# A change to a kernel

A Trainium2 kernel in raw Bass. Each change is traced through the code before it is run; then its result is given, and at the end why.

## The inputs

The reference program's inputs, by name, type and shape:

~~~text
x: float32 [32, 56, 128]
ctx_768: float32 [32, 1500, 96]
g_xattn: float32 [1]
g_ffn: float32 [1]
L0_xattn_Wq: float32 [128, 128]
L0_xattn_bq: float32 [128]
L0_xattn_Wk: float32 [96, 128]
L0_xattn_bk: float32 [128]
L0_xattn_Wv: float32 [96, 128]
L0_xattn_bv: float32 [128]
L0_xattn_Wo: float32 [128, 128]
L0_xattn_bo: float32 [128]
L0_ffn_Wg: float32 [128, 8]
L0_ffn_bg: float32 [8]
L0_ffn_W1: float32 [8, 128, 512]
L0_ffn_b1: float32 [8, 512]
L0_ffn_W2: float32 [8, 512, 128]
L0_ffn_b2: float32 [8, 128]
~~~

## The kernel

This version passes the check below. Parts that the changes do not touch are left out, as marked.

~~~python
from contextlib import ExitStack
import concourse.bass as bass
from concourse import mybir
F32 = mybir.dt.float32
F32R = mybir.dt.float32r
ALU = mybir.AluOpType
ACT = mybir.ActivationFunctionType
AX_X = mybir.AxisListType.X
P = 128
def gated_xattn_moe(nc, x, ctx, g_xattn, g_ffn, Wq, bq, Wk, bk, Wv, bv, Wo, bo,
                    Wg, bg, W1, b1, W2, b2, out):
    B, NQ, D = x.shape
    _, NK, KD = ctx.shape
    HEADS = 16
    HD = D // HEADS
    SCALE = float(HD) ** -0.5
    LN_EPS, GATE_EPS = 1e-5, 1e-12
    KT = 12
    KP = NK // KT
    HQ = HEADS * NQ
    HALF = HQ // 2
    SIDE = P // 2
    CR = KD + 1
    GT = 4
    NG = KT // GT
    CK = GT * KP
    MT = HQ // P
    MN = MT * NG
    PAIRS = HEADS // 2
    PQ = 2 * NQ
    VW = 32
    J, R = 4, 2
    TOK = B * NQ
    TT = TOK // P
    NE, HID = W1.shape[0], W1.shape[2]
    SL = HID // P
    NU = NE * SL
    CH = TOK // HALF
# ... lines 39 to 45 stand in the diff
            return stack.enter_context(nc.sbuf_tensor(name, shape, dt))
        def psum(name, shape):
            return stack.enter_context(nc.psum_tensor(name, shape, F32))
        def sem(name):
            return stack.enter_context(nc.semaphore(name))
        x1_dram = nc.dram_tensor("x1_scratch", [TOK, D], F32, kind="Internal").ap()
        scores_ps = psum("scores_ps", [P, 2, 2, 512])
        prep_ps = psum("prep_ps", [P, 2, 512])
        pv_ps = psum("pv_ps", [P, 512])
        misc_ps = psum("misc_ps", [P, 512])
        ident = sb("ident", [P, P])
# ... lines 57 to 64 left out
        wo = sb("wo", [P, D])
        gate_in = sb("gate_in", [P, 2])
        gate_tanh = sb("gate_tanh", [P, 2])
        bo_b = sb("bo_b", [NQ, D])
        bo_gated = sb("bo_gated", [NQ, D])
        wg = sb("wg", [P, NE])
# ... lines 71 to 83 stand in the diff
        ctxT = sb("ctxT", [CR, KT, KP])
        key_h = sb("key_h", [P, KT, KP], F32R)
        key_l = sb("key_l", [P, KT, KP], F32R)
        maxT = sb("maxT", [MT, P], F32R)
        keys = sb("keys", [P, 2, 2, 2, KT, KP], F32R)
# ... lines 89 to 95 left out
        val_all = sb("val_all", [P, 2, KT, PAIRS, VW])
# ... lines 97 to 100 left out
        x1 = [sb(f"x1_{k}", [NQ, D]) for k in range(2)]
# ... lines 102 to 107 left out
        xn2 = sb("xn2", [NQ, D])
# ... lines 109 to 112 left out
        heads = sb("heads", [NQ, D])
        headsT = sb("headsT", [P, NQ])
# ... lines 115 to 123 stand in the diff
        lmax = sb("lmax", [P, TT])
        lexp = sb("lexp", [P, TT, NE])
# ... lines 126 to 139 stand in the diff
        x1_loaded = sem("x1_loaded")
# ... lines 141 to 144 left out
        tanh_ready = sem("tanh_ready")
# ... lines 146 to 152 stand in the diff
        ln_rstd = [sem(f"ln{n}_rstd") for n in (1, 2)]
        ln_done = [sem(f"ln{n}_done") for n in (1, 2)]
        xn_transposed = sem("xn_transposed")
        xnT_copied = sem("xnT_copied")
# ... lines 157 to 172 left out
        maxT_ready = sem("maxT_ready")
# ... lines 174 to 176 left out
        scored = sem("scored")
        exp_done = sem("exp_done")
        pv_done = sem("pv_done")
        acc_copied = sem("acc_copied")
        acc_transposed = sem("acc_transposed")
        den_ready = sem("den_ready")
        heads_ready = sem("heads_ready")
# ... lines 184 to 187 left out
        x1_ready = sem("x1_ready")
# ... lines 189 to 196 stand in the diff
        gates_transposed = sem("gates_transposed")
# ... lines 198 to 207 stand in the diff
        x1_b = x1_dram.rearrange("(b q) d -> b q d", q=NQ)
# ... lines 209 to 227 left out
        def _(sp):
            sp.dma_start(x_res[0][:], x[0]).then_inc(x_res_loaded[0], 16)
            sp.dma_start(nat[0][:, :, 0:KD], ctx_v[0]).then_inc(nat_loaded[0], 16)
            sp.wait_ge(early_loaded, EARLY_LOADS * 16)
            sp.wait_ge(nat_loaded[0], 16)
            sp.dma_start(x_res[1][:], x[1]).then_inc(x_res_loaded[1], 16)
            sp.dma_start(nat[1][:, :, 0:KD], ctx_v[1]).then_inc(nat_loaded[1], 16)
            for dst, src in ((gate_in[:, 0:1], row(g_xattn).to_broadcast([P, 1])),
# ... lines 236 to 243 stand in the diff
                sp.dma_start(nat[k][:, :, 0:KD], ctx_v[b]).then_inc(nat_loaded[k], 16)
            def copy_keys(b, k):
                sp.wait_ge(k_l_ready, NG * b + NG)
                if not (isinstance(b, int) and b < 2):
                    sp.wait_ge(scored, KT * b - KT)
                halves = (slice(0, SIDE), slice(SIDE, P))
# ... lines 250 to 272 left out
            def main(b, k, ahead, more):
                c, m = b + 1, 1 - k
                if more:
                    load_ctx(b + 3, m)
                if ahead >= 1:
                    copy_keys(c, m)
                if not is_first(b):
                    store(b - 1, m)
                if more:
# ... lines 282 to 300 stand in the diff
            for n in range(4):
                sp.wait_ge(y_ready, n + 1)
                tiles = slice(4 * n, min(4 * n + 4, TT))
                sp.dma_start(out_tok[:, tiles], tok[:, tiles]).then_inc(out_stored, 16)
            sp.wait_ge(out_stored, 64)
        @block.gpsimd
        def _(pool):
# ... lines 308 to 370 left out
            for n, rows in ((0, slice(SIDE, P)), (1, slice(0, SIDE))):
# ... lines 372 to 375 left out
                nc.gpsimd.memset(val[k][:, :, :, HD * 2:VW], 1.0).then_inc(ones_ready, 1)
# ... lines 377 to 387 stand in the diff
                    residual_bias(b + 1, 1 - k, is_first(b))
# ... lines 389 to 402 stand in the diff
                             (wk_rows[0:KD, :], Wk), (wk_rows[KD:CR, :], row(bk)),
                             (wv_rows[0:KD, :], Wv), (wv_rows[KD:CR, :], row(bv))):
                act.dma_start(dst, src).then_inc(early_loaded, 16)
# ... lines 406 to 436 left out
            def finish_acc(b):
                act.wait_ge(pv_done, KT * b + KT)
                nc.scalar.activation(acc[:].rearrange("p r a q -> p (r a q)"), pv_ps[:, 0:R * PQ],
                                     ACT.Copy).then_inc(acc_copied, 1)
            def finish_heads(b):
                act.wait_ge(heads_transposed, b + 1)
                nc.scalar.activation(headsT[:], misc_ps[:, 0:NQ], ACT.Copy).then_inc(headsT_copied, 1)
            def tokens_high(b):
                act.wait_ge(x2_transposed, b + 1)
                nc.scalar.activation(x2_h[:, bass.ds(b * NQ, NQ)], misc_ps[:, 0:NQ], ACT.Copy
                                     ).then_inc(x2_h_ready, 1)
# ... lines 448 to 457 left out
            act.wait_ge(late_loaded, LATE_LOADS * 16)
# ... lines 459 to 466 stand in the diff
            copy_max(0)
            copy_q(1)
            key_high(1, 2)
            def main(b, k, ahead):
                c, d, m, first = b + 1, b + 2, 1 - k, is_first(b)
                for t in range(KT):
                    act.wait_ge(scored, KT * b + t + 1)
                    if not (first and t < 2):
                        act.wait_ge(pv_done, KT * b + t - 1)
                    nc.scalar.activation(prob[t % 2][:].rearrange("p (n q) -> p n q", n=2),
                                         scores_ps[0:KP, t % 2, :, 0:HALF], ACT.Exp,
                                         scale=SCALE).then_inc(exp_done, 1)
# ... lines 479 to 494 left out
                    if ahead >= 2:
# ... lines 496 to 498 left out
                            copy_xnT(d)
# ... lines 500 to 521 stand in the diff
            def norm_stats(n, src, b):
                nc.vector.bn_stats(stats[n][:], src).then_inc(ln_stats[n], 1)
                dve.wait_ge(ln_stats[n], b + 1)
            def norm_var(n):
                nc.vector.bn_aggr(mean_var[n][:], stats[n][:]).then_inc(ln_var[n], 1)
            def norm_apply(n, dst, src, b):
                dve.wait_ge(ln_rstd[n], b + 1)
                nc.vector.tensor_scalar(dst, src, mean_var[n][:, 0:1], rstd[n][:], ALU.subtract, ALU.mult
                                        ).then_inc(ln_done[n], 1)
            def key_low(b, g):
                dve.wait_ge(k_h_ready, NG * b + g + 1)
                tiles = slice(GT * g, GT * g + GT)
# ... lines 534 to 549 left out
            def normalise(b):
                v = misc_ps[0:NQ, :].rearrange("q (r a j w) -> q r a j w", r=R, a=2, j=J)
                dve.wait_ge(acc_transposed, b + 1)
                nc.vector.reciprocal(den_inv[:].rearrange("q (n a) -> q n a", a=1),
                                     misc_ps[0:NQ, :].rearrange("q (n w) -> q n w", w=VW)[:, :, 2 * HD:2 * HD + 1]
                                     ).then_inc(den_ready, 1)
                dve.wait_ge(den_ready, b + 1)
                for a in range(2):
                    for r in range(R):
                        o = heads[:].rearrange("q (r j a d) -> q r a j d", r=R, j=J, a=2)[:, r, a]
                        d = den_inv[:].rearrange("q (r a j w) -> q r a j w", r=R, a=2, w=1)[:, r, a]
                        ins = nc.vector.tensor_tensor(o, v[:, r, a, :, HD * a:HD * a + HD],
                                                      d.to_broadcast([NQ, J, HD]), ALU.mult)
                ins.then_inc(heads_ready, 1)
            def residual(b, k):
                dve.wait_ge(projected, b + 1)
                dve.wait_ge(x_bo_ready, b + 1)
                nc.vector.scalar_tensor_tensor(out=x1[k][:], in0=misc_ps[0:NQ, 0:D], scalar=gate_tanh[0:NQ, 0:1],
                                               in1=x_bo[k][:], op0=ALU.mult, op1=ALU.add).then_inc(x1_ready, 1)
                dve.wait_ge(x1_ready, b + 1)
                norm_stats(1, x1[k][:], b)
            def tokens_low(b):
                dve.wait_ge(x2_h_ready, b + 1)
                cols = bass.ds(b * NQ, NQ)
                nc.vector.tensor_tensor(x2_l[:, cols], misc_ps[:, 0:NQ], x2_h[:, cols].bitcast(F32), ALU.subtract
                                        ).then_inc(x2_l_ready, 1)
# ... lines 576 to 599 left out
            nc.vector.tensor_scalar(bo_gated[:], bo_b[:], gate_tanh[0:NQ, 0:1], None, ALU.mult).then_inc(bo_ready, 1)
# ... lines 601 to 604 left out
            dve.wait_ge(late_loaded, LATE_LOADS * 16)
# ... lines 606 to 615 stand in the diff
                    if not first:
                        if t == 5:
                            residual(b - 1, m)
                            if ahead == 0:
# ... lines 620 to 625 stand in the diff
                        if ahead >= 1 and 1 <= t <= 7:
                            if t == 7 and n == 1 and ahead >= 2:
                                load_stats(d, k)
                            reduce_chunk(c, NG * (t - 1) + n)
                            if t == 5 and n == 0 and not first:
                                norm_var(1)
# ... lines 632 to 637 left out
                    if ahead >= 2:
                        if t == 8:
                            norm_apply(0, xn[:], x_res[k][:], d)
                        if t == 10:
                            key_low(d, 0)
                            key_low(d, 1)
# ... lines 644 to 706 stand in the diff
                w = min(4, TT - 4 * n)
                tiles = tok[:, 4 * n:4 * n + w, :].rearrange("p t d -> p (t d)")
                nc.vector.scalar_tensor_tensor(out=tiles, in0=scores_ps[:, n // 2, n % 2, 0:w * P],
                                               scalar=gate_tanh[:, 1:2], in1=tiles,
                                               op0=ALU.mult, op1=ALU.add).then_inc(y_ready, 1)
        @block.tensor
        def _(pe):
            mm = nc.tensor.matmul
# ... lines 715 to 789 left out
            def value_tile(b, k, t, first):
# ... lines 791 to 795 left out
                for r in range(R):
                    for j in range(J):
                        p = J * r + j
                        last = mm(pv_ps[VW * j:VW * j + VW, r * PQ:(r + 1) * PQ], val[k][:, t, p, :],
# ... lines 800 to 802 left out
            def transpose_acc(b):
                for r in range(R):
                    for a in range(2):
                        n = 2 * r + a
                        last = nc.tensor.transpose(misc_ps[0:NQ, n * P:(n + 1) * P], acc[:, r, a, :], ident[:])
                last.then_inc(acc_transposed, 1)
            def transpose_heads(b):
                nc.tensor.transpose(misc_ps[:, 0:NQ], heads[:], ident[0:NQ, 0:NQ]).then_inc(heads_transposed, 1)
# ... lines 811 to 816 stand in the diff
            pe.wait_ge(ones_ready, 2)
            ctx_transpose(0, 0, 0)
            ctx_transpose(0, 0, 1)
            pe.wait_ge(ln_done[0], 1)
# ... lines 821 to 827 left out
            for n in range(MN):
# ... lines 829 to 834 left out
                mm(scores_ps[:, (n % 4) // 2, n % 2, 0:CK],
                   q_h[0][:].rearrange("p h q -> p (h q)")[:, n // NG * P:(n // NG + 1) * P],
                   key_h[:, GT * g:GT * g + GT, :], start=True, stop=True).then_inc(max_scored, 1)
# ... lines 838 to 842 left out
                        ctx_transpose(1, 1, g)
# ... lines 844 to 850 stand in the diff
            project_keys(1, 1)
            transpose_xn(1)
            pe.wait_ge(xnT_copied, 3)
            pe.wait_ge(neg_max_ready, 1)
            max_row(0)
            pe.wait_ge(maxT_ready, 1)
# ... lines 857 to 859 left out
            def main(b, k, ahead):
                c, d, m, first = b + 1, b + 2, 1 - k, is_first(b)
                for t in range(KT):
# ... lines 863 to 873 left out
                    if not first:
                        if t == 2:
                            pe.wait_ge(acc_copied, b)
                            if ahead >= 1:
# ... lines 878 to 883 stand in the diff
                            pe.wait_ge(ln_done[1], b)
                            if ahead >= 1:
                                pe.wait_ge(val_copied, NG * c + NG)
                    if ahead == 1 and t == 8:
                        ready_for_max(b, first)
                    if ahead >= 2 and t == 10:
                        pe.wait_ge(ln_done[0], d + 1)
# ... lines 891 to 906 left out
                    if ahead >= 2:
# ... lines 908 to 916 left out
                        if t == 11:
                            project_q(d)
# ... lines 919 to 990 stand in the diff
                                               sumT[:, t * P:(t + 1) * P], ident[:])
                last.then_inc(y_transposed, 1)
# ... lines 993 to 1012 left out
~~~

## The check

Each version is built for the chip and then run in the instruction-level simulator with its race detector on. The run must end, and the outputs must be finite and agree with the reference within bounds. A version can fail by a data race, a semaphore race, a deadlock, NaN or inf, wrong values, a read of memory that it has not written, or a refusal by the build. The simulator fills memory that was never written with NaN and refuses most reads of bytes that still belong to an earlier tile.

## Change 1, to the kernel above

~~~diff
--- before.py
+++ after.py
@@ -39,7 +39,11 @@
     TOP = 2
     VALUE_STEPS = (0, 5, 6)
     GATE_STEPS = 19
-    EARLY_LOADS, LATE_LOADS = 6, 9
+    GATED = TT // 2
+    SLOTS = 4
+    LAG = 3
+    STAGES = 3
+    EARLY_LOADS, LATE_LOADS = 6, 8
     assert KT * KP == NK and MT * P == HQ and TT * P == TOK and CH * HALF == TOK and D == P
     with ExitStack() as stack:
         def sb(name, shape, dt=F32):
@@ -71,13 +75,10 @@
         wg_h = sb("wg_h", [P, NE], F32R)
         wg_l = sb("wg_l", [P, NE], F32R)
         bg_b = sb("bg_b", [P, NE])
-        w1 = sb("w1", [P, NE, HID])
-        b1_rows = sb("b1_rows", [NU, P])
-        b1_c = sb("b1_c", [P, NU])
-        w2 = sb("w2", [P, NU, D])
-        b2_r = sb("b2_r", [2 * NE, D])
-        b2_h = sb("b2_h", [2 * NE, D], F32R)
-        b2_l = sb("b2_l", [2 * NE, D], F32R)
+        w1_h = sb("w1_h", [P, NE, HID], F32R)
+        w1_l = sb("w1_l", [P, NE, HID], F32R)
+        b_rows = sb("b_rows", [NU + NE, P])
+        b_cols = sb("b_cols", [P, NU + NE])
         lower = sb("lower", [P, NE, NE])
         expert_pick = sb("expert_pick", [2 * NE, NE, P], F32R)
         nat = [sb(f"nat{k}", [KP, KT, CR]) for k in range(2)]
@@ -115,9 +116,19 @@
         x2_h = sb("x2_h", [P, TOK], F32R)
         x2_l = sb("x2_l", [P, TOK], F32R)
         keys_flat = keys[:].rearrange("p a b c t n -> p (a b c t n)")
-        w1_h = keys_flat[:, 0:NE * HID].rearrange("p (e h) -> p e h", e=NE)
-        w1_l = keys_flat[:, NE * HID:2 * NE * HID].rearrange("p (e h) -> p e h", e=NE)
+        w2_hl = keys_flat[:, 0:2 * NU * D].rearrange("p (e a s d) -> p e a s d", e=NE, a=2, s=SL)
+        w2_early = 2 * KT * KP * 2 // (2 * HID)
+        gelu_hl = keys_flat[:, 2 * NU * D:2 * NU * D + 2 * SLOTS * HALF]
+        gelu_h, gelu_l = (gelu_hl[:, n * SLOTS * HALF:(n + 1) * SLOTS * HALF].rearrange("p (s q) -> p s q", s=SLOTS)
+                          for n in range(2))
+        val0_flat = val_all[:, 0].rearrange("p t a d -> p (t a d)")
+        gelu = val0_flat[:, 0:SLOTS * HALF].rearrange("p (s q) -> p s q", s=SLOTS)
+        scaled_out = val0_flat[:, SLOTS * HALF:(SLOTS + 2) * HALF].rearrange("p (s q) -> p s q", s=2)
+        gate_rows = val_all[:, 1].rearrange("p t a d -> p (t a d)")[:, 0:2 * HALF].rearrange("p (s q) -> p s q", s=2)
+        gate_hl = val0_flat[:, (SLOTS + 2) * HALF:(SLOTS + 2) * HALF + TT * 2 * NE].bitcast(F32R) \
+            .rearrange("p (t e) -> p t e", t=TT)
         tok = sb("tok", [P, TT, D])
+        stage = tok[:].rearrange("p t d -> p (t d)")[:, 0:STAGES * HID].rearrange("p (n h) -> p n h", n=STAGES)
         sumT = sb("sumT", [P, TOK])
         gT2 = sb("gT2", [2 * NE, TOK], F32R)
         logit = sb("logit", [P, TT, NE])
@@ -126,14 +137,11 @@
         lsum = sb("lsum", [P, TT])
         gates = sb("gates", [P, TT, NE])
         rank = sb("rank", [P, TT, NE])
-        cmp_gt = sumT[:, 0:HALF * 2].rearrange("p (t n) -> p t n", t=TT)
-        cmp_eq = sumT[:, HALF * 2:].rearrange("p (t n) -> p t n", t=TT)
-        gate_hl = key_h[:].rearrange("p t n -> p (t n)")[:, 0:TT * 2 * NE].rearrange("p (t e) -> p t e", t=TT)
-        gelu, gated = (val_all[:, k].rearrange("p t a d -> p (t a d)")[:, 0:3 * HALF]
-                       .rearrange("p (n q) -> p n q", n=3) for k in range(2))
+        cmp_gt = sumT[:, HALF * 2:HALF * 3].rearrange("p (t n) -> p t n", t=GATED)
+        cmp_eq = sumT[:, HALF * 3:].rearrange("p (t n) -> p t n", t=GATED)
         early_loaded = sem("early_loaded")
         late_loaded = sem("late_loaded")
-        w_loaded = sem("w_loaded")
+        stage_loaded = [sem(f"stage_loaded{n}") for n in range(STAGES)]
         nat_loaded = [sem(f"nat_loaded{k}") for k in range(2)]
         x_res_loaded = [sem(f"x_res_loaded{k}") for k in range(2)]
         x1_stored = [sem(f"x1_stored{k}") for k in range(2)]
@@ -146,7 +154,7 @@
         weights_split = sem("weights_split")
         wq_ready = sem("wq_ready")
         bo_ready = sem("bo_ready")
-        b1_transposed = sem("b1_transposed")
+        b_transposed = sem("b_transposed")
         ln_stats = [sem(f"ln{n}_stats") for n in (1, 2)]
         ln_var = [sem(f"ln{n}_var") for n in (1, 2)]
         ln_eps = [sem(f"ln{n}_eps") for n in (1, 2)]
@@ -189,8 +197,8 @@
         x2_transposed = sem("x2_transposed")
         x2_h_ready = sem("x2_h_ready")
         x2_l_ready = sem("x2_l_ready")
-        w1_h_ready = sem("w1_h_ready")
-        w1_split = sem("w1_split")
+        w_h_ready = sem("w_h_ready")
+        w_split = sem("w_split")
         logits_done = sem("logits_done")
         gate_step = sem("gate_step")
         gate_exp = sem("gate_exp")
@@ -198,10 +206,13 @@
         gates_copied = sem("gates_copied")
         hidden_done = sem("hidden_done")
         gelu_done = sem("gelu_done")
+        gelu_h_ready = sem("gelu_h_ready")
+        gelu_l_ready = sem("gelu_l_ready")
         spread_done = sem("spread_done")
-        gated_done = sem("gated_done")
+        spread_copied = sem("spread_copied")
+        multiplied = sem("multiplied")
+        scaled = sem("scaled")
         summed = sem("summed")
-        sum_copied = sem("sum_copied")
         y_transposed = sem("y_transposed")
         y_ready = sem("y_ready")
         ctx_v = ctx.rearrange("b (p t) c -> b p t c", t=KT)
@@ -236,8 +247,7 @@
                              (gate_in[:, 1:2], row(g_ffn).to_broadcast([P, 1])),
                              (bo_b[:], row(bo).to_broadcast([NQ, D])),
                              (wo[:], Wo), (wg[:], Wg), (bg_b[:], row(bg).to_broadcast([P, NE])),
-                             (b1_rows[:], b1.rearrange("e (s p) -> (e s) p", p=P)),
-                             (b2_r[0:NE, :], b2), (b2_r[NE:2 * NE, :], b2)):
+                             (b_rows[0:NU, :], b1.rearrange("e (s p) -> (e s) p", p=P)), (b_rows[NU:, :], b2)):
                 sp.dma_start(dst, src).then_inc(late_loaded, 16)
             def load_ctx(b, k):
                 sp.wait_ge(ctx_transposed, NG * b - NG)
@@ -282,19 +292,36 @@
                     load_x(b + 3, m)
                 if ahead >= 1:
                     place_max(c, m)
+            def load_weights(i):
+                if i >= STAGES:
+                    sp.wait_ge(w_split, i - STAGES + 1)
+                src = W1[i:i + 1].rearrange("e d (s h) -> d (e s) h", s=SL) if i < NE else \
+                    W2[i - NE:i - NE + 1].rearrange("e (s p) d -> p (e s) d", p=P)
+                sp.dma_start(stage[:, i % STAGES].rearrange("p (s h) -> p s h", s=SL), src
+                             ).then_inc(stage_loaded[i % STAGES], 16)
             load_ctx(2, 0)
             copy_keys(0, 0)
             place_max(0, 0)
             load_x(2, 0)
             main(0, 0, 2, True)
-            sp.dma_start(w1[:], W1.rearrange("e d h -> d e h")).then_inc(w_loaded, 16)
-            sp.dma_start(w2[:], W2.rearrange("e (s p) d -> p (e s) d", p=P)).then_inc(w_loaded, 16)
+            for i in range(STAGES):
+                load_weights(i)
             with sp.Fori(0, (B - 4) // 2) as i:
                 main(2 * i + 1, 1, 2, True)
                 main(2 * i + 2, 0, 2, True)
-            for b in range(B - 3, B):
-                main(b, b % 2, min(2, B - 1 - b), False)
+            main(B - 3, 1, 2, False)
+            for i in range(3, 6):
+                load_weights(i)
+            main(B - 2, 0, 1, False)
+            for i in range(6, 9):
+                load_weights(i)
+            main(B - 1, 1, 0, False)
+            for i in range(9, 14):
+                load_weights(i)
             store(B - 1, 1)
+            for i in range(14, 2 * NE):
+                load_weights(i)
+            sp.wait_ge(w_split, 2 * NE)
             for k in range(2):
                 sp.wait_ge(x1_stored[k], 16 * (B // 2))
             sp.dma_start(tok[:], x1_tok).then_inc(x1_loaded, 16)
@@ -377,11 +404,23 @@
             pool.wait_ge(ones_ready, 8)
             pool.wait_ge(bo_ready, 1)
             residual_bias(0, 0, True)
+            def split_weights(i):
+                n = i % STAGES
+                high, low = (w1_h[:, i], w1_l[:, i]) if i < NE else \
+                    (w2_hl[:, i - NE, a].rearrange("p s d -> p (s d)") for a in range(2))
+                pool.wait_ge(stage_loaded[n], 16 * (i // STAGES + 1))
+                nc.gpsimd.tensor_copy(high, stage[:, n]).then_inc(w_h_ready, 1)
+                pool.wait_ge(w_h_ready, i + 1)
+                nc.gpsimd.tensor_tensor(out=low, in0=stage[:, n], in1=high.bitcast(F32),
+                                        op=ALU.subtract).then_inc(w_split, 1)
             def main(b, k, ahead):
                 if ahead >= 1:
                     if not is_first(b):
                         pool.wait_ge(scored, KT * b)
                     diagonals(b + 1, 1 - k)
+                if isinstance(b, int) and b >= B - 3:
+                    for e in (0, 1, 2) if b == B - 3 else (3, 4, 5) if b == B - 2 else (6, 7):
+                        split_weights(e)
                 if not is_first(b):
                     root(1, b)
                 if ahead >= 1:
@@ -389,14 +428,14 @@
                 if ahead >= 2:
                     root(0, b + 3)
             batches(pool, main)
+            pool.wait_ge(scored, KT * (B - 1))
+            for e in range(4):
+                split_weights(NE + e)
             root(1, B)
-            pool.wait_ge(scored, KT * B)
-            pool.wait_ge(w_loaded, 32)
-            for e in range(NE):
-                nc.gpsimd.tensor_copy(w1_h[:, e], w1[:, e]).then_inc(w1_h_ready, 1)
-                pool.wait_ge(w1_h_ready, e + 1)
-                nc.gpsimd.tensor_tensor(out=w1_l[:, e], in0=w1[:, e], in1=w1_h[:, e].bitcast(F32),
-                                        op=ALU.subtract).then_inc(w1_split, 1)
+            for e in range(4, NE):
+                if e == w2_early:
+                    pool.wait_ge(scored, KT * B)
+                split_weights(NE + e)
         @block.scalar
         def _(act):
             for dst, src in ((wq[:, 0, :], Wq), (bq_c[:, 0:1], column(bq)),
@@ -459,8 +498,8 @@
             nc.scalar.activation(gate_tanh[:], gate_in[:], ACT.Tanh).then_inc(tanh_ready, 1)
             for g in range(NG):
                 copy_ctx(1, g)
-            act.wait_ge(b1_transposed, 1)
-            nc.scalar.activation(b1_c[:], misc_ps[:, 0:NU], ACT.Copy).then_inc(xnT_copied, 1)
+            act.wait_ge(b_transposed, 1)
+            nc.scalar.activation(b_cols[:], misc_ps[:, 0:NU + NE], ACT.Copy).then_inc(xnT_copied, 1)
             key_high(1, 0)
             key_high(1, 1)
             copy_xnT(1)
@@ -500,22 +539,41 @@
                         if t == 11:
                             key_high(d, 2)
                             copy_q(d)
+                if ahead == 1:
+                    gate_exps(0)
+            def gate_exps(part):
+                act.wait_ge(gate_step, GATE_STEPS * part + 3)
+                tiles = slice(GATED * part, GATED * part + GATED)
+                nc.scalar.activation(lexp[:, tiles], logit[:, tiles], ACT.Exp).then_inc(gate_exp, 1)
             batches(act, main)
-            finish_acc(B - 1)
-            finish_heads(B - 1)
-            tokens_high(B - 1)
-            act.wait_ge(gate_step, 3)
-            nc.scalar.activation(lexp[:], logit[:], ACT.Exp).then_inc(gate_exp, 1)
-            with act.Fori(0, CH) as n:
+            def gelu_high(n, u):
+                act.wait_ge(gelu_done, NU * n + u + 1)
+                if not (isinstance(n, int) and NU * n + u < SLOTS):
+                    act.wait_ge(multiplied, NU * n + u + 1 - SLOTS)
+                nc.scalar.activation(gelu_h[:, u % SLOTS, :], gelu[:, u % SLOTS, :], ACT.Copy
+                                     ).then_inc(gelu_h_ready, 1)
+            def chunk(n):
+                begin = isinstance(n, int)
+                if begin:
+                    finish_acc(B - 1)
                 for u in range(NU):
                     act.wait_ge(hidden_done, NU * n + u + 1)
-                    if u >= 3:
-                        act.wait_ge(gated_done, NU * n + u - 2)
-                    nc.scalar.activation(gelu[:, u % 3, :], scores_ps[:, (u % 4) // 2, u % 2, 0:HALF], ACT.Gelu,
-                                         bias=b1_c[:, u:u + 1]).then_inc(gelu_done, 1)
-                act.wait_ge(summed, NU * n + NU)
-                nc.scalar.activation(sumT[:, bass.ds(n * HALF, HALF)], pv_ps[:, 0:HALF],
-                                     ACT.Copy).then_inc(sum_copied, 1)
+                    if not (begin and u < SLOTS):
+                        act.wait_ge(gelu_l_ready, NU * n + u + 1 - SLOTS)
+                    nc.scalar.activation(gelu[:, u % SLOTS, :], scores_ps[:, (u % 4) // 2, u % 2, 0:HALF], ACT.Gelu,
+                                         bias=b_cols[:, u:u + 1]).then_inc(gelu_done, 1)
+                    if not (begin and u == 0):
+                        gelu_high(n, u - 1)
+                    if begin and u == 1:
+                        finish_heads(B - 1)
+                    if begin and u == 4:
+                        tokens_high(B - 1)
+                    if begin and u == 8:
+                        gate_exps(1)
+            chunk(0)
+            with act.Fori(1, CH) as n:
+                chunk(n)
+            gelu_high(CH - 1, NU - 1)
         @block.vector
         def _(dve):
             H0, H1 = slice(0, SIDE), slice(SIDE, P)
@@ -606,10 +664,8 @@
             nc.vector.tensor_copy(expert_pick[:], sumT[0:2 * NE, 0:NE * P].rearrange("g (e p) -> g e p", e=NE)
                                   ).then_inc(weights_split, 1)
             nc.vector.tensor_copy(wg_h[:], wg[:]).then_inc(weights_split, 1)
-            nc.vector.tensor_copy(b2_h[:], b2_r[:]).then_inc(weights_split, 1)
-            dve.wait_ge(weights_split, 3)
+            dve.wait_ge(weights_split, 2)
             nc.vector.tensor_tensor(wg_l[:], wg[:], wg_h[:].bitcast(F32), ALU.subtract).then_inc(weights_split, 1)
-            nc.vector.tensor_tensor(b2_l[:], b2_r[:], b2_h[:].bitcast(F32), ALU.subtract).then_inc(weights_split, 1)
             def main(b, k, ahead):
                 c, d, m, first = b + 1, b + 2, 1 - k, is_first(b)
                 for t in range(KT):
@@ -620,6 +676,8 @@
                                 norm_var(1)
                         if t == 6:
                             norm_apply(1, xn2[:], x1[m][:], b - 1)
+                    if ahead == 0 and t == 4:
+                        copy_gates(0, lambda n: prep_ps[:, n])
                     for n in range(NG):
                         if t == 2 and n == 2 and not first:
                             normalise(b - 1)
@@ -644,63 +702,125 @@
                         if t == 11:
                             key_low(d, 2)
                             split_q(d)
+                if ahead == 1:
+                    for i in range(GATE_STEPS):
+                        gate(0, i)
+            def gate(part, i):
+                if i == 0:
+                    dve.wait_ge(logits_done, part + 1)
+                else:
+                    dve.wait_ge(gate_step, GATE_STEPS * part + i)
+                t = slice(GATED * part, GATED * part + GATED)
+                lo, ex, ga, ra, ma, su = (v[:, t] for v in (logit, lexp, gates, rank, lmax, lsum))
+                def over_experts(v):
+                    return v.rearrange("p (t a) -> p t a", a=1).to_broadcast([P, GATED, NE])
+                if i == 0:
+                    ins = nc.vector.tensor_tensor(
+                        lo, misc_ps[:, 0:GATED * NE].rearrange("p (t e) -> p t e", e=NE),
+                        bg_b[:].rearrange("p (a e) -> p a e", a=1).to_broadcast([P, GATED, NE]), ALU.add)
+                elif i == 1:
+                    ins = nc.vector.reduce_max(ma, lo, AX_X)
+                elif i == 2:
+                    ins = nc.vector.tensor_tensor(lo, lo, over_experts(ma), ALU.subtract)
+                elif i == 3:
+                    dve.wait_ge(gate_exp, part + 1)
+                    ins = nc.vector.reduce_sum(su, ex, AX_X)
+                elif i == 4:
+                    ins = nc.vector.reciprocal(ma, su)
+                elif i == 5:
+                    ins = nc.vector.tensor_tensor(ga, ex, over_experts(ma), ALU.mult)
+                elif i in (6, 7):
+                    other = ga.rearrange("p t (a f) -> p t a f", a=1).to_broadcast([P, GATED, NE, NE])
+                    mine = ga.rearrange("p t (e a) -> p t e a", a=1).to_broadcast([P, GATED, NE, NE])
+                    ins = nc.vector.tensor_tensor(
+                        (cmp_gt if i == 6 else cmp_eq).rearrange("p t (e f) -> p t e f", f=NE),
+                        other, mine, ALU.is_gt if i == 6 else ALU.is_equal)
+                elif i == 8:
+                    ins = nc.vector.tensor_tensor(
+                        cmp_eq, cmp_eq, lower[:].rearrange("p e f -> p (e f)").rearrange("p (a n) -> p a n", a=1)
+                        .to_broadcast([P, GATED, NE * NE]), ALU.mult)
+                elif i == 9:
+                    ins = nc.vector.tensor_tensor(cmp_gt, cmp_gt, cmp_eq, ALU.add)
+                elif i == 10:
+                    ins = nc.vector.reduce_sum(ra, cmp_gt.rearrange("p t (e f) -> p t e f", f=NE), AX_X)
+                elif i == 11:
+                    ins = nc.vector.tensor_scalar(ra, ra, TOP - 0.5, None, ALU.is_lt)
+                elif i == 12:
+                    ins = nc.vector.tensor_tensor(ga, ga, ra, ALU.mult)
+                elif i == 13:
+                    ins = nc.vector.reduce_sum(su, ga, AX_X)
+                elif i == 14:
+                    ins = nc.vector.tensor_scalar(su, su, GATE_EPS, None, ALU.max)
+                elif i == 15:
+                    ins = nc.vector.reciprocal(ma, su)
+                elif i == 16:
+                    ins = nc.vector.tensor_tensor(ga, ga, over_experts(ma), ALU.mult)
+                elif i == 17:
+                    ins = nc.vector.tensor_copy(gate_hl[:, t, 0:NE], ga)
+                else:
+                    ins = nc.vector.tensor_tensor(gate_hl[:, t, NE:2 * NE], ga, gate_hl[:, t, 0:NE].bitcast(F32),
+                                                  ALU.subtract)
+                ins.then_inc(gate_step, 1)
+            def copy_gates(part, bank):
+                for n in range(2):
+                    first, w = (GATED * part + 4 * n) * P, (4, GATED - 4)[n] * P
+                    dve.wait_ge(gates_transposed, 2 * part + n + 1)
+                    nc.vector.tensor_copy(gT2[:, first:first + w], bank(n)[0:2 * NE, 0:w]).then_inc(gates_copied, 1)
             batches(dve, main)
-            normalise(B - 1)
-            residual(B - 1, 1)
-            norm_var(1)
-            norm_apply(1, xn2[:], x1[1][:], B - 1)
-            tokens_low(B - 1)
-            steps = [0]
-            def step(ins):
-                steps[0] += 1
-                ins.then_inc(gate_step, 1)
-                dve.wait_ge(gate_step, steps[0])
-            def over_experts(v):
-                return v.rearrange("p (t a) -> p t a", a=1).to_broadcast([P, TT, NE])
-            dve.wait_ge(logits_done, 1)
-            step(nc.vector.tensor_tensor(logit[:], misc_ps[:, 0:TT * NE].rearrange("p (t e) -> p t e", e=NE),
-                                         bg_b[:].rearrange("p (a e) -> p a e", a=1).to_broadcast([P, TT, NE]),
-                                         ALU.add))
-            step(nc.vector.reduce_max(lmax[:], logit[:], AX_X))
-            step(nc.vector.tensor_tensor(logit[:], logit[:], over_experts(lmax[:]), ALU.subtract))
-            dve.wait_ge(gate_exp, 1)
-            step(nc.vector.reduce_sum(lsum[:], lexp[:], AX_X))
-            step(nc.vector.reciprocal(lmax[:], lsum[:]))
-            step(nc.vector.tensor_tensor(gates[:], lexp[:], over_experts(lmax[:]), ALU.mult))
-            other = gates[:].rearrange("p t (a f) -> p t a f", a=1).to_broadcast([P, TT, NE, NE])
-            mine = gates[:].rearrange("p t (e a) -> p t e a", a=1).to_broadcast([P, TT, NE, NE])
-            gt = cmp_gt.rearrange("p t (e f) -> p t e f", f=NE)
-            eq = cmp_eq.rearrange("p t (e f) -> p t e f", f=NE)
-            step(nc.vector.tensor_tensor(gt, other, mine, ALU.is_gt))
-            step(nc.vector.tensor_tensor(eq, other, mine, ALU.is_equal))
-            step(nc.vector.tensor_tensor(cmp_eq, cmp_eq,
-                                         lower[:].rearrange("p e f -> p (e f)").rearrange("p (a n) -> p a n", a=1)
-                                         .to_broadcast([P, TT, NE * NE]), ALU.mult))
-            step(nc.vector.tensor_tensor(cmp_gt, cmp_gt, cmp_eq, ALU.add))
-            step(nc.vector.reduce_sum(rank[:], gt, AX_X))
-            step(nc.vector.tensor_scalar(rank[:], rank[:], TOP - 0.5, None, ALU.is_lt))
-            step(nc.vector.tensor_tensor(gates[:], gates[:], rank[:], ALU.mult))
-            step(nc.vector.reduce_sum(lsum[:], gates[:], AX_X))
-            step(nc.vector.tensor_scalar(lsum[:], lsum[:], GATE_EPS, None, ALU.max))
-            step(nc.vector.reciprocal(lmax[:], lsum[:]))
-            step(nc.vector.tensor_tensor(gates[:], gates[:], over_experts(lmax[:]), ALU.mult))
-            step(nc.vector.tensor_copy(gate_hl[:, :, 0:NE], gates[:]))
-            step(nc.vector.tensor_tensor(gate_hl[:, :, NE:2 * NE], gates[:], gate_hl[:, :, 0:NE].bitcast(F32),
-                                         ALU.subtract))
-            for n in range(4):
-                w = min(4, TT - 4 * n) * P
-                dve.wait_ge(gates_transposed, n + 1)
-                nc.vector.tensor_copy(gT2[:, 512 * n:512 * n + w], prep_ps[0:2 * NE, n % 2, 0:w]
-                                      ).then_inc(gates_copied, 1)
-            with dve.Fori(0, CH) as n:
+            def gelu_low(n, u):
+                dve.wait_ge(gelu_h_ready, NU * n + u + 1)
+                nc.vector.tensor_tensor(gelu_l[:, u % SLOTS, :], gelu[:, u % SLOTS, :],
+                                        gelu_h[:, u % SLOTS, :].bitcast(F32), ALU.subtract).then_inc(gelu_l_ready, 1)
+            def scale(n, e, cols):
+                dve.wait_ge(multiplied, SL * (NE * n + e + 1))
+                dve.wait_ge(spread_copied, NE * n + e + 1)
+                if not (isinstance(n, int) and NE * n + e < 2):
+                    dve.wait_ge(summed, NE * n + e - 1)
+                out_e = (pv_ps, misc_ps)[e % 2][:, 0:HALF]
+                nc.vector.scalar_tensor_tensor(out=scaled_out[:, e % 2, :], in0=out_e,
+                                               scalar=b_cols[:, NU + e % NE:NU + e % NE + 1],
+                                               in1=gate_rows[:, e % 2, :], op0=ALU.add, op1=ALU.mult).then_inc(scaled, 1)
+            def add(n, e, cols):
+                dve.wait_ge(scaled, NE * n + e + 1)
+                if e == 0:
+                    ins = nc.vector.tensor_copy(sumT[:, cols], scaled_out[:, 0, :])
+                else:
+                    ins = nc.vector.tensor_tensor(sumT[:, cols], sumT[:, cols], scaled_out[:, e % 2, :], ALU.add)
+                ins.then_inc(summed, 1)
+            def copy_spread(n, e):
+                dve.wait_ge(spread_done, NE * n + e + 1)
+                nc.vector.tensor_copy(gate_rows[:, e % 2, :], prep_ps[:, e % 2, 0:HALF]).then_inc(spread_copied, 1)
+            def chunk(n):
+                begin = isinstance(n, int)
+                tokens = bass.ds(n * HALF, HALF)
                 for u in range(NU):
-                    dve.wait_ge(gelu_done, NU * n + u + 1)
-                    if u % SL == 0:
-                        dve.wait_ge(spread_done, NE * n + u // SL + 1)
-                    if u >= 3:
-                        dve.wait_ge(summed, NU * n + u - 2)
-                    nc.vector.tensor_tensor(gated[:, u % 3, :], prep_ps[:, (u // SL) % 2, 0:HALF], gelu[:, u % 3, :],
-                                            ALU.mult).then_inc(gated_done, 1)
+                    if begin and u == 0:
+                        normalise(B - 1)
+                    if begin and u == 1:
+                        residual(B - 1, 1)
+                        norm_var(1)
+                    if begin and u == 3:
+                        norm_apply(1, xn2[:], x1[1][:], B - 1)
+                    gelu_low(n, u)
+                    if begin and u == 4:
+                        tokens_low(B - 1)
+                    e = (u - SL - 1) // SL if u % SL == 1 else (u - SL - 2) // SL
+                    cols = tokens if e >= 0 else bass.ds(n * HALF - HALF, HALF)
+                    if u % SL == 1 and not (begin and e < 0):
+                        scale(n, e, cols)
+                    if u % SL == 2 and not (begin and e < 0):
+                        add(n, e, cols)
+                    if u % SL == 3:
+                        copy_spread(n, u // SL)
+                    if begin and 5 <= u < 5 + GATE_STEPS:
+                        gate(1, u - 5)
+                if begin:
+                    copy_gates(1, lambda n: scores_ps[:, 0, n])
+            chunk(0)
+            with dve.Fori(1, CH) as n:
+                chunk(n)
+            scale(CH, -1, None)
+            add(CH, -1, slice(TOK - HALF, TOK))
             dve.wait_ge(x1_loaded, 16)
             for n in range(4):
                 dve.wait_ge(y_transposed, n + 1)
@@ -811,6 +931,20 @@
             def project(b):
                 pe.wait_ge(headsT_copied, b + 1)
                 mm(misc_ps[0:NQ, 0:D], headsT[:], wo[:], start=True, stop=True).then_inc(projected, 1)
+            def make_logits(part):
+                for t in range(GATED):
+                    o = misc_ps[:, t * NE:(t + 1) * NE]
+                    cols = slice((GATED * part + t) * P, (GATED * part + t + 1) * P)
+                    mm(o, x2_h[:, cols], wg_h[:], start=True, stop=False)
+                    mm(o, x2_h[:, cols], wg_l[:], start=False, stop=False)
+                    last = mm(o, x2_l[:, cols], wg_h[:], start=False, stop=True)
+                last.then_inc(logits_done, 1)
+            def transpose_gates(part, bank):
+                for t in range(GATED):
+                    last = nc.tensor.transpose(bank(t // 4)[0:2 * NE, (t % 4) * P:(t % 4 + 1) * P],
+                                               gate_hl[:, GATED * part + t, :].bitcast(F32), ident[:])
+                    if t in (3, GATED - 1):
+                        last.then_inc(gates_transposed, 1)
             def transpose_x2(b):
                 nc.tensor.transpose(misc_ps[:, 0:NQ], xn2[:], ident[0:NQ, 0:NQ]).then_inc(x2_transposed, 1)
             pe.wait_ge(consts_ready, 1)
@@ -844,7 +978,8 @@
                 if n == 10:
                     pe.wait_ge(late_loaded, LATE_LOADS * 16)
                     pe.wait_ge(val_copied, NG)
-                    nc.tensor.transpose(misc_ps[:, 0:NU], b1_rows[:], ident[0:NU, 0:NU]).then_inc(b1_transposed, 1)
+                    nc.tensor.transpose(misc_ps[:, 0:NU + NE], b_rows[:], ident[0:NU + NE, 0:NU + NE]
+                                        ).then_inc(b_transposed, 1)
             project_keys(1, 0)
             pe.wait_ge(xnT_copied, 2)
             pe.wait_ge(ln_done[0], 2)
@@ -878,6 +1013,7 @@
                                 pe.wait_ge(val_copied, NG * c + 1)
                             else:
                                 pe.wait_ge(x2_l_ready, b - 1)
+                                pe.wait_ge(gate_step, 1)
                         if t == 3:
                             pe.wait_ge(heads_ready, b)
                         if t == 7:
@@ -919,72 +1055,94 @@
                             project_keys(d, 2)
                     if ahead >= 1 and t == 8:
                         max_row(c)
+                    if ahead == 1 and t == 9:
+                        pe.wait_ge(maxT_ready, c + 1)
+                        pe.wait_ge(weights_split, 3)
+                        make_logits(0)
+                    if ahead == 0 and t == 3:
+                        pe.wait_ge(gate_step, GATE_STEPS)
+                        transpose_gates(0, lambda n: prep_ps[:, n])
             batches(pe, main)
             value_tile(B - 1, 1, KT - 1, False)
-            pe.wait_ge(acc_copied, B)
-            pe.wait_ge(x2_l_ready, B - 1)
-            transpose_acc(B - 1)
-            pe.wait_ge(heads_ready, B)
-            transpose_heads(B - 1)
-            project(B - 1)
-            pe.wait_ge(ln_done[1], B)
-            transpose_x2(B - 1)
-            pe.wait_ge(x2_l_ready, B)
-            pe.wait_ge(weights_split, 5)
-            for t in range(TT):
-                o = misc_ps[:, t * NE:(t + 1) * NE]
-                mm(o, x2_h[:, t * P:(t + 1) * P], wg_h[:], start=True, stop=False)
-                mm(o, x2_h[:, t * P:(t + 1) * P], wg_l[:], start=False, stop=False)
-                last = mm(o, x2_l[:, t * P:(t + 1) * P], wg_h[:], start=False, stop=True)
-            last.then_inc(logits_done, 1)
-            pe.wait_ge(gate_step, GATE_STEPS)
+            def hidden(n, u):
+                e, s = u // SL, u % SL
+                tokens = bass.ds(n * HALF, HALF)
+                o = scores_ps[:, (u % 4) // 2, u % 2, 0:HALF]
+                wh = w1_h[:, e, s * P:(s + 1) * P]
+                mm(o, wh, x2_h[:, tokens], start=True, stop=False)
+                mm(o, wh, x2_l[:, tokens], start=False, stop=False)
+                mm(o, w1_l[:, e, s * P:(s + 1) * P], x2_h[:, tokens], start=False, stop=True
+                   ).then_inc(hidden_done, 1)
+            def second(n, u):
+                e = (u // SL) % NE
+                pe.wait_ge(gelu_l_ready, NU * n + u + 1)
+                if isinstance(n, int) and n == 0 and u % SL == 0:
+                    pe.wait_ge(w_split, NE + e + 1)
+                    if e == 0:
+                        pe.wait_ge(acc_copied, B)
+                    if e == 1:
+                        pe.wait_ge(gate_step, GATE_STEPS + 1)
+                if u % SL == 0 and not (isinstance(n, int) and NE * n + e < 2):
+                    pe.wait_ge(scaled, NE * n + e - 1)
+                o = (pv_ps, misc_ps)[e % 2][:, 0:HALF]
+                s = u % SLOTS
+                high, low = (w2_hl[:, e, a, u % SL, :] for a in range(2))
+                mm(o, high, gelu_h[:, s, :], start=(u % SL == 0), stop=False)
+                mm(o, high, gelu_l[:, s, :], start=False, stop=False)
+                mm(o, low, gelu_h[:, s, :], start=False, stop=(u % SL == SL - 1)
+                   ).then_inc(multiplied, 1)
+            def chunk(n):
+                begin = isinstance(n, int)
+                for u in range(NU):
+                    if not (begin and u < 4):
+                        pe.wait_ge(gelu_done, NU * n + u - 3)
+                    if u % SL == 0 and not (begin and u < 2 * SL):
+                        pe.wait_ge(spread_copied, NE * n + u // SL - 1)
+                    if begin:
+                        if u == 0:
+                            pe.wait_ge(gates_copied, 2)
+                            pe.wait_ge(w_split, NE)
+                            pe.wait_ge(acc_copied, B)
+                            pe.wait_ge(x2_l_ready, B - 1)
+                        if u == 1:
+                            pe.wait_ge(heads_ready, B)
+                        if u == 4:
+                            pe.wait_ge(ln_done[1], B)
+                        if u == 6:
+                            pe.wait_ge(x2_l_ready, B)
+                    hidden(n, u)
+                    if u % SL == 0:
+                        mm(prep_ps[:, (u // SL) % 2, 0:HALF], expert_pick[:, u // SL, :],
+                           gT2[:, bass.ds(n * HALF, HALF)], start=True, stop=True).then_inc(spread_done, 1)
+                    if begin:
+                        if u == 0:
+                            transpose_acc(B - 1)
+                        if u == 1:
+                            transpose_heads(B - 1)
+                        if u == 2:
+                            project(B - 1)
+                        if u == 4:
+                            transpose_x2(B - 1)
+                        if u == 6:
+                            make_logits(1)
+                    if not (begin and u < LAG):
+                        second(n, u - LAG)
+                if begin:
+                    pe.wait_ge(gelu_done, NU - 2)
+                    pe.wait_ge(gate_step, 2 * GATE_STEPS)
+                    transpose_gates(1, lambda n: scores_ps[:, 0, n])
+                    pe.wait_ge(gates_copied, 4)
+            chunk(0)
+            with pe.Fori(1, CH) as n:
+                chunk(n)
             for n in range(4):
-                if n >= 2:
-                    pe.wait_ge(gates_copied, n - 1)
-                w = min(4, TT - 4 * n)
-                for t in range(4 * n, 4 * n + w):
-                    last = nc.tensor.transpose(prep_ps[0:2 * NE, n % 2, (t % 4) * P:(t % 4 + 1) * P],
-                                               gate_hl[:, t, :].bitcast(F32), ident[:])
-                last.then_inc(gates_transposed, 1)
-            pe.wait_ge(gates_copied, 4)
-            pe.wait_ge(w1_split, NE)
-            pe.wait_ge(w_loaded, 32)
-            with pe.Fori(0, CH) as n:
-                tokens = bass.ds(n * HALF, HALF)
-                def hidden(u):
-                    e, s = u // SL, u % SL
-                    o = scores_ps[:, (u % 4) // 2, u % 2, 0:HALF]
-                    wh = w1_h[:, e, s * P:(s + 1) * P]
-                    mm(o, wh, x2_h[:, tokens], start=True, stop=False)
-                    mm(o, wh, x2_l[:, tokens], start=False, stop=False)
-                    mm(o, w1_l[:, e, s * P:(s + 1) * P], x2_h[:, tokens], start=False, stop=True
-                       ).then_inc(hidden_done, 1)
-                def accumulate(u):
-                    mm(pv_ps[:, 0:HALF], w2[:, u, :], gated[:, u % 3, :], start=False, stop=(u == NU - 1)
-                       ).then_inc(summed, 1)
-                for u in range(NU):
-                    if u >= 4:
-                        pe.wait_ge(gelu_done, NU * n + u - 3)
-                    if u % SL == 0 and u >= 2 * SL:
-                        pe.wait_ge(gated_done, NU * n + u - SL)
-                    if u == 2:
-                        pe.wait_ge(gelu_done, NU * n + 1)
-                    hidden(u)
-                    if u % SL == 0:
-                        e = u // SL
-                        mm(prep_ps[:, e % 2, 0:HALF], expert_pick[:, e, :], gT2[:, tokens],
-                           start=True, stop=True).then_inc(spread_done, 1)
-                    if u == 2:
-                        mm(pv_ps[:, 0:HALF], b2_h[:], gT2[:, tokens], start=True, stop=False)
-                        mm(pv_ps[:, 0:HALF], b2_l[:], gT2[:, tokens], start=False, stop=False)
-                    if u >= 2:
-                        pe.wait_ge(gated_done, NU * n + u - 1)
-                        accumulate(u - 2)
-                for u in (NU - 2, NU - 1):
-                    pe.wait_ge(gated_done, NU * n + u + 1)
-                    accumulate(u)
-            for n in range(4):
-                pe.wait_ge(sum_copied, min(4, (4 * n + 4) * P // HALF + 1))
+                if n < 2:
+                    pe.wait_ge(gelu_done, CH * NU)
+                    pe.wait_ge(summed, NE * (CH - 1))
+                if n == 2:
+                    for u in range(-LAG, 0):
+                        second(CH, u)
+                    pe.wait_ge(summed, NE * CH)
                 w = min(4, TT - 4 * n)
                 for t in range(4 * n, 4 * n + w):
                     last = nc.tensor.transpose(scores_ps[:, n // 2, n % 2, (t % 4) * P:(t % 4 + 1) * P],
~~~

### Trace

1. The hunks, in the diff's order.
- Constants: `GATED`, `SLOTS = 4`, `LAG = 3`, `STAGES = 3`; `LATE_LOADS` goes from 9 to 8.
- Buffers: `w1`, `w2` and the `b2` tensors go. `w1_h`/`w1_l`, `b_rows`/`b_cols` arrive. `w2_hl` and `gelu_hl` alias `keys`. `gelu`, `scaled_out`, `gate_hl` alias `val_all[:, 0]`, `gate_rows` aliases `val_all[:, 1]`, and `stage` aliases `tok`.
- Semaphores: `stage_loaded`, `w_h_ready`, `w_split`, `gelu_h_ready`, `gelu_l_ready`, `spread_copied`, `multiplied`, `scaled`.
- SP: `load_weights` is spread over the batches. Pool: `split_weights`.
- ACT: `gate_exps`, `gelu_high`, `chunk`. DVE: `gate`, `copy_gates`, `gelu_low`, `scale`, `add`, `copy_spread`, `chunk`.
- PE: `make_logits`, `transpose_gates`, `hidden`, `second`, `chunk`, and the tail.

2. Shapes. The old `cmp_gt` view gives TT·NE² = 2·HALF. With NE = 8 and HALF = 8·NQ this means B = 32, CH = 4 and TT = NQ/4. `MT * P == HQ` and the four output groups leave TT = 14 or 16. `gate_hl` ends at 6·HALF + TT·16, against 12·8·32 = 3072 columns. TT = 14 gives 2688 + 224 = 2912, which fits. TT = 16 gives 3328, which does not. So NQ = 56 and HALF = 448 are inferred. `u % SL == 3` and 19 gate steps from u = 5 fit SL = 4, NU = 32 (HID = 512).

3. Late loads: gate_in twice, bo, wo, wg, bg and two `b_rows` pieces make 8, equal to `LATE_LOADS`. `stage` takes 1536 of tok's 1792 columns. `b_rows` has 40 partitions, transposed with `ident[0:40]`. `weights_split` now totals 3, which is what PE waits for.

4. Does the weight stream block? SP loads 3 to 5 wait for `w_split` 1 to 3, which Pool raises in main(B-3). Loads 6 to 8 wait for 4 to 6, raised in main(B-2). Load 13 waits for 11. Pool reaches 8 in main(B-1) and 12 from its next four splits. Load 14 comes after `store(B - 1, 1)`, which needs x1_ready and not `root(1, B)`. `stage_loaded[n]` reaches 16·(i//3+1) with one load in flight per slot. The x1 load into `tok` follows `w_split` 16. The stream runs.

5. `w2_hl` over `keys`: Pool waits for `scored` ≥ KT·(B−1) before experts 0 to 3, then for KT·B at `w2_early`. The leading keys dimension appears to be parity, but the lines that index it are left out. The gelu pair needs 8192 + 3584 columns and so lies in the second part. Its first write follows `hidden_done`, and the Trainium skill, in "TensorE: Matmul & The Clock Gate", says matmuls complete in program order. So the scores of batch 31 are done by then.

6. `gate_hl` over `val_all[:, 0]`: does part 0 overwrite live values? It takes columns 2688 to 2800, inside value tile 10 (2560 to 2815). Batch B−2 has k = 0. DVE writes it at steps 17 and 18, at the end of main(B−2). Step 3 waits for `gate_exp`, which ACT issues after exp t = 11. That exp waited for `pv_done` ≥ KT·b + 10, meaning tiles 0 to 9. Tile 10's read is ordered only if PE issues it before score 11, and PE lines 891 to 906 are left out. This stays a possible race, not a settled one.

7. First trips of chunk 0. PE u=0 issues hidden 0, spread 0 and transpose_acc. DVE normalises, and PE u=1 transposes heads. ACT u=1 does gelu 1, gelu_high 0 and finish_heads. PE u=2 projects. DVE u=1 does residual and norm_var, and Pool's root follows its four splits. DVE u=3 runs norm_apply before gelu_low(3), so PE u=4 gets `ln_done`. ACT u=4 does tokens_high. DVE u=4 needs gelu_h 5, from ACT u=5, from hidden 6, which PE u=5 issues. Then tokens_low releases PE u=6. `make_logits(1)` comes before second(0,3), and `gate(1,0)` at DVE u=5 releases the `gate_step` 20 wait at PE u=7. No cycle here.

8. Middle trip, u=8. ACT: gelu 8 waits for `gelu_l_ready` 5, gelu_high 7 waits for `multiplied` 4, and gate_exps(1) waits for `gate_step` 22, given by DVE u=7. DVE u=7 needs gelu_h 8, which ACT issues before gate_exps. DVE u=8 takes gate step 3 after gelu_h 9, from ACT u=9. This runs.

9. Last trip, u=31, on ACT. Each trip does `gelu_high(n, u - 1)`, and `if not (begin and u == 0)` skips the first. Chunk 0 therefore issues gelu_high 0 to 30, and `gelu_h_ready` stands at 31. gelu_high for unit 31 comes only in the Fori trip n=1, u=0, after `act.wait_ge(hidden_done, NU * n + u + 1)`, which is 33.

10. Last trip on DVE. `gelu_low(n, u)` at u=31 waits for `gelu_h_ready` ≥ 32. `copy_gates(1, ...)` stands after the whole u loop, behind this wait. `gates_copied` is 2 at this point, from part 0.

11. Last trip on PE. After u=31, `pe.wait_ge(gelu_done, NU - 2)` is met at 30 and `gate_step` 38 is met, since DVE issued gate(1,18) at u=23. PE transposes the gates, then `pe.wait_ge(gates_copied, 4)` stands before any hidden of chunk 1. `hidden_done` stays at 32.

12. Closing the loop: PE needs `gates_copied` 4 from DVE. DVE needs `gelu_h_ready` 32 from ACT. ACT needs `hidden_done` 33 from PE. Could another increment break it? The other gelu_high, `gelu_high(CH - 1, NU - 1)`, is behind the Fori. Only `hidden` increments `hidden_done`, and only `copy_gates` increments `gates_copied`. Each wait sits on its engine's in-order stream. The cycle needs nothing from the omitted lines and does not depend on timing.

13. The remaining tail: `second(CH, u)` for u = −3 to −1 supplies multiplied 126 to 128, and DVE's scale(CH, −1) wants 4·32 = 128. These counts agree, but execution does not get there.

14. Weighing: the end of chunk 0 holds a three-engine cycle on every schedule. The unordered look of `gate_hl` against value tile 10 would come earlier, but it rests on lines left out. The forecast is a hang, with PE on `gates_copied`, DVE on `gelu_h_ready` and ACT on `hidden_done`.

Verdict before the run: it deadlocks (chance of passing: 3 in 100).

### Result

The version failed with a data race.

~~~text
RaceCondition: Single-core race (core 0)
WRITE(val_all) without proper synchronization with prior op READ(val_all) which is PE instruction #6349, but this WRITE is only synchronized with PE instructions through #6344.
Prior Instruction I-4306 :  PE Matmult out=[dt.float32@pv_ps_set+112:[[512, 32], [1, 112]]] in=[dt.float32@prob0_set+448:[[896, 125], [1, 112]], dt.float32@val_all_set+2688:[[6144, 125], [1, 32]]] start_tensor_calc=False stop_tensor_calc=False tile_size=(128, 32) tile_position=(0, 0) 
Current Instruction I-2151 : DVE TensorCopy wait:S[gate_step]>=17 out=[dt.float32r@val_all_set+2688:[[6144, 128], [16, 7], [1, 8]]] in=[dt.float32@gates_set:[[112, 128], [1, 56]]]  update:S[gate_step]++1
~~~

## Trying a fix

Step 6 found it: WRITE +2688 at `gate_step` 17 is DVE's `gate(0, 17)`; READ #6349 is PE's tile 10. DVE, ordered through #6344, needs `pv_done` KT·(B−1)−1, only in part 0. Steps 9 to 12 hold too, so `copy_gates(1, ...)` must precede `gelu_low(0, 31)`.

~~~diff
--- before.py
+++ after.py
@@ -757,4 +757,6 @@
                     ins = nc.vector.tensor_tensor(ga, ga, over_experts(ma), ALU.mult)
                 elif i == 17:
+                    if part == 0:
+                        dve.wait_ge(pv_done, KT * (B - 1) - 1)
                     ins = nc.vector.tensor_copy(gate_hl[:, t, 0:NE], ga)
                 else:
@@ -802,4 +804,6 @@
                     if begin and u == 3:
                         norm_apply(1, xn2[:], x1[1][:], B - 1)
+                    if begin and u == NU - 1:
+                        copy_gates(1, lambda n: scores_ps[:, 0, n])
                     gelu_low(n, u)
                     if begin and u == 4:
@@ -815,6 +819,4 @@
                     if begin and 5 <= u < 5 + GATE_STEPS:
                         gate(1, u - 5)
-                if begin:
-                    copy_gates(1, lambda n: scores_ps[:, 0, n])
             chunk(0)
             with dve.Fori(1, CH) as n:
~~~

Tile 10 of batch B−2 raises `pv_done` to the awaited count, and nothing PE needs for it waits on gate step 18. At unit 31, PE needs only `gelu_l_ready` 29 and `gelu_done` 30 before transposing the gates, so the moved copy can run and release chunk 1. The likely placement of value tile 10 in left-out lines and another alias race later in the long tail are the remaining risks; a pass is more likely. Chance of passing: 80 in 100.

The patched version passed the check.

The run confirms that the patched version meets no race and ends; the patched version was not run on a chip. Neither change was tested alone. The new wait counts the last reader of part 0's columns. "PE needs only" omits `pe.wait_ge(gate_step, 2 * GATE_STEPS)`, `w_split` 16 and `scaled` 6. "Must precede" is too strong: ACT could issue unit 31's `gelu_high` in chunk 0 instead.

## Why change 1 failed

The deciding rule comes from the message and the code: a write over shared bytes whose last reader is on another engine needs a wait that covers that reader. Before the change all gate steps came after the batches. The Trainium skill's "Trainium Architecture — The Big Picture" calls unsynced access to the same memory a real hazard, so a chip is exposed too; whether bytes would be corrupted there was not run.

For the hang, the rule is that a wait may not stand ahead of the work that leads to its own increment.

The trace in hindsight. Step 6 found the right bytes, batch, writer and `pv_done` count, but left it as "a possible race". Step 14 then ranked it below the hang.

Printed code pointed further without settling it. `value_tile(B - 1, 1, KT - 1, False)` after `batches(pe, main)` suggests that the value tiles trail the scores by one trip. Whether tile 10 comes before or after score 11 within that trip stands in lines left out; the message fits tile 10 coming after it. The write falls at the end of main(B−2), well before chunk 0 ends.

The cycle of steps 9 to 12 holds against the code, though the first run never reached it. The patched version lacks it: `copy_gates(1, ...)` now stands before `gelu_low` at u = 31, so PE gets `gates_copied` 4 and issues hidden 33.

In the earlier passing kernel `gate_hl` lay in `key_h`.

To carry over. When a change moves work into a running pipeline and places its output over a live buffer, find the last reader of those exact columns and check that the writer's wait chain counts that reader, not the tile before it.
